# A change to a kernel

A Trainium2 kernel in Tile for eight cores. Each change is traced through the code before it is run; then its result is given, and at the end why.

## The inputs

From the reference program:

~~~python
kernel_name = 'mk_seq_preln_d1_jaxref_r4_333e51'
~~~

The reference program's inputs, by name, type and shape, before any split over the cores:

~~~text
L0_attn_u: bfloat16 [8, 1024, 256]
L0_attn_W_in: bfloat16 [2088, 256]
L0_attn_conv_w: bfloat16 [544, 1, 4]
L0_attn_conv_b: bfloat16 [544]
L0_attn_dt_bias: bfloat16 [8]
L0_attn_A_log: bfloat16 [8]
L0_attn_D_param: bfloat16 [8]
L0_attn_ln_gamma: bfloat16 [512]
L0_attn_ln_beta: bfloat16 [512]
L0_attn_W_gate: bfloat16 [512, 512]
L0_attn_b_gate: bfloat16 [512]
L0_attn_W_out: bfloat16 [256, 1024]
L0_ffn_W_fc: bfloat16 [1024, 256]
L0_ffn_ln_w: bfloat16 [1024]
L0_ffn_ln_b: bfloat16 [1024]
L0_ffn_W_proj: bfloat16 [256, 1024]
~~~

## The kernel

This version passes the check below.

~~~python
import contextlib
import concourse.bass as bass
from concourse import mybir
from concourse.kernels.custom_comms.operand import get_peer_info
from concourse.libnrt import ArmIdentity
BF = mybir.dt.bfloat16
F32 = mybir.dt.float32
ALU = mybir.AluOpType
AF = mybir.ActivationFunctionType
P = 128
T = 1024
NT = 8
D = 256
DI = 512
H = 8
N = 16
HID = 1024
def input_shard_spec():
    return {"L0_attn_u": (("core_a", "core_b", "hbm"), None, None)}
def kernel(tc, ins, outs):
    nc = tc.nc
    V, S, G, PE, SP = nc.vector, nc.scalar, nc.gpsimd, nc.tensor, nc.sync
    MM = PE.matmul
    u = ins["L0_attn_u"]
    W_in = ins["L0_attn_W_in"]
    conv_w = ins["L0_attn_conv_w"]
    conv_b = ins["L0_attn_conv_b"]
    out = outs[0]
    X = mybir.AxisListType.X
    with contextlib.ExitStack() as es:
        per = es.enter_context(tc.sbuf_pool(name="per", bufs=1))
        wk = es.enter_context(tc.sbuf_pool(name="wk", bufs=2))
        pbig = es.enter_context(tc.psum_pool(name="pbig", bufs=3))
        psm = es.enter_context(tc.psum_pool(name="psm", bufs=2))
        early = contextlib.ExitStack()
        pa = early.enter_context(tc.sbuf_pool(name="pa", bufs=1))
        wk3 = early.enter_context(tc.sbuf_pool(name="wk3", bufs=3))
        def pt(name, shape, dt=BF):
            return per.tile(shape, dt, name=name)
        def pe_(name, shape, dt=BF):
            return pa.tile(shape, dt, name=name)
        def row(ap1d):
            return ap1d.unsqueeze(0).broadcast_to((P, ap1d.shape[0]))
        S.preload_act_table_set("natural_log_exp_and_others")
        U = pt("U", [P, NT, D])
        for q in range(4):
            SP.dma_start(out=U[:, q * 2:(q + 1) * 2, :], in_=u[0, q * 256:(q + 1) * 256, :].rearrange("(i p) d -> p i d", p=P))
        WbT = pe_("WbT", [P, 2, 48])
        SP.dma_start_transpose(out=WbT[:], in_=W_in[2040:2088, :])
        WxT = pe_("WxT", [P, 2, DI])
        SP.dma_start_transpose(out=WxT[:], in_=W_in[1536:2048, :])
        cwbc = pe_("cwbc", [P, 32, 4])
        S.dma_start(out=cwbc[:].rearrange("p c k -> p (c k)"), in_=row(conv_w[DI:DI + 32, 0, :].rearrange("c k -> (c k)")))
        brow = pe_("brow", [P, 552])
        V.memset(brow[:].bitcast(F32), 0.0)
        S.dma_start(out=brow[0:1, 0:544], in_=conv_b[:].unsqueeze(0))
        S.dma_start(out=brow[0:1, 544:552], in_=ins["L0_attn_dt_bias"][:].unsqueeze(0))
        alog = pt("alog", [P, H])
        S.dma_start(out=alog[:], in_=row(ins["L0_attn_A_log"][:]))
        cw = pe_("cw", [P, 4, 4])
        S.dma_start(out=cw[:], in_=conv_w[0:DI, 0, :].rearrange("(b p) k -> p b k", p=P))
        WzT = pe_("WzT", [P, 2, 1024])
        SP.dma_start_transpose(out=WzT[:, :, DI:2 * DI], in_=W_in[DI:2 * DI, :])
        SP.dma_start_transpose(out=WzT[:, :, 0:DI], in_=W_in[0:DI, :])
        vr = pt("vr", [P, P])
        V.memset(vr[:].bitcast(F32), 0.0)
        r0 = 0
        for nm, n in (("L0_attn_ln_gamma", 4), ("L0_attn_ln_beta", 4), ("L0_attn_b_gate", 4), ("L0_ffn_ln_w", 8), ("L0_ffn_ln_b", 8)):
            SP.dma_start(out=vr[r0:r0 + n, :], in_=ins[nm][:].rearrange("(b p) -> b p", p=P))
            r0 += n
        dpar = pt("dpar", [P, H])
        SP.dma_start(out=dpar[:], in_=row(ins["L0_attn_D_param"][:]))
        WfT = pt("WfT", [P, 2, HID])
        SP.dma_start_transpose(out=WfT[:], in_=ins["L0_ffn_W_fc"][:, :])
        WpT = pt("WpT", [P, 8, D])
        SP.dma_start_transpose(out=WpT[:], in_=ins["L0_ffn_W_proj"][:, :])
        WgT = pt("WgT", [P, 4, DI])
        SP.dma_start_transpose(out=WgT[:], in_=ins["L0_attn_W_gate"][:, :])
        WoT = pt("WoT", [P, 8, D])
        SP.dma_start_transpose(out=WoT[:], in_=ins["L0_attn_W_out"][:, :])
        onesb = pt("onesb", [P, P])
        G.memset(onesb[:], 1.0)
        ident = pt("ident", [P, P])
        G.affine_select(ident[:], onesb[:], pattern=[[-1, P]], compare_op=ALU.is_equal, fill=0.0, base=0, channel_multiplier=1)
        epsb = pt("epsb", [P, 1], F32)
        G.memset(epsb[:], 1e-5)
        mhalf = pt("mhalf", [P, 2], F32)
        G.memset(mhalf[:], -0.5)
        onesf = pt("onesf", [P, P], F32)
        G.memset(onesf[:], 1.0)
        T80 = pe_("T80", [P, NT, 80])
        G.memset(T80[:].rearrange("p a b -> p (a b)").bitcast(F32), 0.0)
        tri = pe_("tri", [P, P], F32)
        G.affine_select(tri[:], onesf[:], pattern=[[1, P]], compare_op=ALU.is_ge, fill=0.0, base=0, channel_multiplier=-1)
        W4 = pe_("W4", [P, 2, 4, 40])
        G.memset(W4[:].rearrange("p a b c -> p (a b c)").bitcast(F32), 0.0)
        xnT = pe_("xnT", [P, 2, 3 + T])
        V.memset(xnT[:, :, 0:3], 0.0)
        mv1 = pt("mv1", [P, NT, 2], F32)
        lv1 = pt("lv1", [P, NT], F32)
        rs1 = pt("rs1", [P, NT], F32)
        for hf in range(2):
            tp = psm.tile([P, 2, 512], BF, name="sm")
            sl4 = slice(hf * 4, hf * 4 + 4)
            for ii in range(4):
                i = hf * 4 + ii
                st = wk.tile([P, 6], F32, name="bnst")
                V.bn_stats(st[:], U[:, i, :])
                V.bn_aggr(mv1[:, i, :], st[:])
            S.activation(lv1[:, sl4], mv1[:, sl4, 1], AF.Ln, bias=epsb[:])
            S.activation(rs1[:, sl4], lv1[:, sl4], AF.Exp, scale=-0.5)
            for ii in range(4):
                i = hf * 4 + ii
                xn = wk.tile([P, D], BF, name="xn", bufs=4)
                V.tensor_scalar(xn[:], U[:, i, :], mv1[:, i, 0:1], rs1[:, i:i + 1], op0=ALU.subtract, op1=ALU.mult)
                for dk in range(2):
                    PE.transpose(tp[:, dk, ii * P:(ii + 1) * P], xn[:, dk * P:(dk + 1) * P], ident[:])
            S.copy(xnT[:, :, 3 + hf * 512:3 + (hf + 1) * 512], tp[:])
            if hf == 0:
                for dk in range(2):
                    V.tensor_tensor(W4[:, dk, :, 0:32], WbT[:, dk, 8:40].unsqueeze(1).broadcast_to((P, 4, 32)),
                                    cwbc[:].rearrange("p c k -> p k c"), op=ALU.mult)
                V.tensor_copy(W4[:, :, 3, 32:40], WbT[:, :, 40:48])
        cwf = pe_("cwf", [P, 4, 4], F32)
        G.tensor_copy(cwf[:], cw[:])
        hmask = pt("hmask", [P, H], F32)
        G.affine_select(hmask[:], onesf[:, 0:H], pattern=[[-N, H]], compare_op=ALU.is_ge, fill=0.0, base=0, channel_multiplier=1)
        G.affine_select(hmask[:], hmask[:], pattern=[[N, H]], compare_op=ALU.is_ge, fill=0.0, base=N - 1, channel_multiplier=-1)
        sel = []
        for nm, bases in (("selv", (0, 8)), ("selc", (64, 72))):
            parts = []
            for j, b0 in enumerate(bases):
                t = pt(f"{nm}{j}", [P, H], F32)
                G.affine_select(t[:], onesf[:, 0:H], pattern=[[-1, H]], compare_op=ALU.is_equal, fill=0.0, base=-b0, channel_multiplier=1)
                parts.append(t)
            G.tensor_tensor(parts[0][:], parts[0][:], parts[1][:], op=ALU.add)
            sel.append(parts[0])
        selv, selc = sel
        lsel = pt("lsel", [P, 2], F32)
        G.affine_select(lsel[:, 0:1], onesf[:, 0:1], pattern=[[0, 1]], compare_op=ALU.is_ge, fill=0.0, base=-64, channel_multiplier=1)
        G.affine_select(lsel[:, 1:2], onesf[:, 0:1], pattern=[[0, 1]], compare_op=ALU.is_ge, fill=0.0, base=15, channel_multiplier=-1)
        BC80 = pe_("BC80", [P, 2, NT, 80])
        G.memset(BC80[:].rearrange("p a b c -> p (a b c)").bitcast(F32), 0.0)
        diag = pe_("diag", [P, 4, 4, P])
        for b in range(4):
            for k in range(4):
                G.tensor_scalar(diag[:, b, k, :], ident[:], cwf[:, b, k:k + 1], None, op0=ALU.mult)
        dI = pe_("dI", [P, H, P])
        G.tensor_tensor(dI[:], ident[:].unsqueeze(1).broadcast_to((P, H, P)), dpar[:].unsqueeze(2).broadcast_to((P, H, P)), op=ALU.mult)
        bmask = pe_("bmask", [P, H, 64])
        G.tensor_copy(bmask[:], hmask[:].unsqueeze(2).broadcast_to((P, H, 64)))
        bcp = psm.tile([P, NT, 40], F32, name="sm")
        for i in range(NT):
            MM(bcp[:, i, :], onesb[:], brow[:, 512:552], start=True, stop=False)
            for k in range(4):
                for dk in range(2):
                    MM(bcp[:, i, :], xnT[:, dk, i * P + k:i * P + k + P], W4[:, dk, k, :], start=False, stop=(k == 3 and dk == 1))
        bcs = pe_("bcs", [P, NT, 40], F32)
        V.tensor_copy(bcs[:], bcp[:])
        c3 = lambda name, dt=F32: per.tile([P, NT, H], dt, name=name)
        dtx = bcs[:, :, 32:40]
        ab = c3("ab")
        V.scalar_tensor_tensor(ab[:], dtx, -1.0, dtx, op0=ALU.mult, op1=ALU.max)
        ee = c3("ee")
        aneg = per.tile([P, H], F32, name="aneg")
        S.activation(aneg[:], alog[:], AF.Exp)
        S.activation(ee[:], ab[:], AF.Exp, scale=-1.0)
        sl = c3("sl")
        S.activation(sl[:], ee[:], AF.Ln, bias=1.0)
        dt = c3("dt")
        V.scalar_tensor_tensor(dt[:], dtx, 0.0, sl[:], op0=ALU.max, op1=ALU.add)
        a = c3("a")
        V.scalar_tensor_tensor(a[:], dt[:], -1.0, aneg[:].unsqueeze(1).broadcast_to((P, NT, H)), op0=ALU.mult, op1=ALU.mult)
        dtc = c3("dtc")
        V.tensor_scalar(dtc[:], dt[:], 1e-19, None, op0=ALU.max)
        lnd = c3("lnd")
        S.activation(lnd[:], dtc[:], AF.Ln)
        xpT = pe_("xpT", [P, 4, 3 + T])
        V.memset(xpT[:, :, 0:3], 0.0)
        x0T = pe_("x0T", [P, 4, T])
        mlpT = pt("mlpT", [P, 4, T])
        def proj(wcol, Wt):
            pp = pbig.tile([P, T], F32, name="big")
            for hf in range(2):
                for dk in range(2):
                    MM(pp[:, hf * 512:(hf + 1) * 512], Wt[:, dk, wcol:wcol + P], xnT[:, dk, 3 + hf * 512:3 + (hf + 1) * 512], start=(dk == 0), stop=(dk == 1))
            return pp
        for b in range(2):
            pp = proj(b * P, WxT)
            S.copy(xpT[:, b, 3:3 + T], pp[:])
        cump = psm.tile([P, 2, NT * H], F32, name="sm")
        MM(cump[:, 0, :], tri[:], a[:].rearrange("p c h -> p (c h)"), start=True, stop=True)
        MM(cump[:, 1, :], onesf[:], a[:].rearrange("p c h -> p (c h)"), start=True, stop=True)
        cum = c3("cum")
        V.tensor_copy(cum[:], cump[:, 0, :].rearrange("p (c h) -> p c h", h=H))
        wv = c3("wv")
        V.tensor_tensor(wv[:], lnd[:], cum[:], op=ALU.subtract)
        V.tensor_copy(T80[:, :, 0:8], cum[:])
        V.tensor_tensor(T80[:, :, 8:16], cum[:], T80[:, :, 0:8], op=ALU.subtract)
        V.tensor_copy(T80[:, :, 64:72], wv[:])
        V.tensor_tensor(T80[:, :, 72:80], wv[:], T80[:, :, 64:72], op=ALU.subtract)
        pp = proj(2 * P, WxT)
        S.copy(xpT[:, 2, 3:3 + T], pp[:])
        hlp = psm.tile([80, T], BF, name="sm")
        for c in range(NT):
            PE.transpose(hlp[:, c * P:(c + 1) * P], T80[:, c, :], ident[:])
        pp = proj(3 * P, WxT)
        HL = pe_("HL", [80, T])
        V.tensor_copy(HL[:], hlp[:])
        L = pe_("L", [80, T])
        V.tensor_scalar(L[:], HL[:], lsel[0:80, 0:1], lsel[0:80, 1:2], op0=ALU.mult, op1=ALU.add)
        R = pe_("R", [80, H, T])
        for h in range(H):
            (G if h in (2, 5) else V).tensor_scalar(R[:, h, :], HL[:], selv[0:80, h:h + 1], selc[0:80, h:h + 1], op0=ALU.mult, op1=ALU.add)
        S.copy(xpT[:, 3, 3:3 + T], pp[:])
        tot = c3("tot")
        V.tensor_copy(tot[:], cump[:, 1, :].rearrange("p (c h) -> p c h", h=H))
        we = c3("we")
        V.tensor_tensor(we[:], wv[:], tot[:], op=ALU.add)
        tsel = c3("tsel")
        V.tensor_tensor(tsel[:], tot[:], hmask[:].unsqueeze(1).broadcast_to((P, NT, H)), op=ALU.mult)
        dsum = pt("dsum", [P, NT], F32)
        V.tensor_reduce(dsum[:], tsel[:], op=ALU.add, axis=X)
        ecum = c3("ecum", BF)
        S.activation(ecum[:], cum[:], AF.Exp)
        wend = c3("wend", BF)
        S.activation(wend[:], we[:], AF.Exp)
        dec = pt("dec", [P, NT], F32)
        S.activation(dec[:], dsum[:], AF.Exp)
        sg = pe_("sg", [P, NT, 32], F32)
        S.activation(sg[:], bcs[:, :, 0:32], AF.Exp, scale=-1.0)
        S.activation(sg[:], sg[:], AF.Ln, bias=1.0)
        S.activation(sg[:], sg[:], AF.Exp, scale=-1.0)
        BC = pe_("BC", [P, NT, 32])
        V.tensor_tensor(BC[:], bcs[:, :, 0:32], sg[:], op=ALU.mult)
        for j in range(2):
            V.tensor_copy(BC80[:, j, :, 0:N], BC[:, :, j * N:(j + 1) * N])
        Bw = pe_("Bw", [P, NT, H, N])
        Cw = pe_("Cw", [P, NT, H, N])
        for dst, o, wgt in ((Cw, N, ecum), (Bw, 0, wend)):
            G.tensor_tensor(dst[:], BC[:, :, o:o + N].unsqueeze(2).broadcast_to((P, NT, H, N)), wgt[:].unsqueeze(3).broadcast_to((P, NT, H, N)), op=ALU.mult)
        E = pe_("E", [P, NT, H, P])
        bT = pe_("bT", [80, 2, T])
        CwT = pe_("CwT", [P, T])
        CB = pe_("CB", [P, NT, P])
        def epexp(c):
            ep = pbig.tile([P, T], F32, name="big")
            for j in range(2):
                MM(ep[:, j * 512:(j + 1) * 512], L[:, c * P:(c + 1) * P], R[:, j * 4:(j + 1) * 4, c * P:(c + 1) * P], start=True, stop=True)
            S.activation(E[:, c].rearrange("p h t -> p (h t)"), ep[:], AF.Exp)
            G.affine_select(E[:, c], E[:, c], pattern=[[0, H], [1, P]], compare_op=ALU.is_ge, fill=0.0, base=0, channel_multiplier=-1)
        def mulM(c):
            V.tensor_tensor(E[:, c], E[:, c], CB[:, c, :].unsqueeze(1).broadcast_to((P, H, P)), op=ALU.mult)
        def x0proj(b):
            pp = proj(DI + b * P, WzT)
            S.copy(x0T[:, b, :], pp[:])
        x0proj(0)
        epexp(0)
        for j in range(2):
            tp = psm.tile([80, T], BF, name="sm")
            for c in range(NT):
                PE.transpose(tp[:, c * P:(c + 1) * P], BC80[:, j, c, :], ident[:])
            V.tensor_copy(bT[:, j, :], tp[:])
        epexp(1)
        x0proj(1)
        epexp(2)
        for g in range(2):
            cbp = psm.tile([P, 4, P], F32, name="sm")
            for cc in range(4):
                c = g * 4 + cc
                MM(cbp[:, cc, :], bT[:, 0, c * P:(c + 1) * P], bT[:, 1, c * P:(c + 1) * P], start=True, stop=True)
            V.tensor_copy(CB[:, g * 4:(g + 1) * 4, :], cbp[:])
        epexp(3)
        mulM(0)
        mulM(1)
        x0proj(2)
        epexp(4)
        mulM(2)
        tp = psm.tile([P, T], BF, name="sm")
        for c in range(NT):
            PE.transpose(tp[:, c * P:(c + 1) * P], Cw[:, c].rearrange("p h n -> p (h n)"), ident[:])
        V.tensor_copy(CwT[:], tp[:])
        epexp(5)
        mulM(3)
        x0proj(3)
        epexp(6)
        mulM(4)
        epexp(7)
        vp = psm.tile([P, P], BF, name="sm")
        PE.transpose(vp[:], vr[:], ident[:])
        vecf = pt("vecf", [P, 28], F32)
        V.tensor_copy(vecf[:], vp[:, 0:28])
        hbg = pt("hbg", [P, 4], F32)
        V.tensor_scalar(hbg[:], vecf[:, 8:12], 0.5, None, op0=ALU.mult)
        asum = pt("asum", [P, 2, 2], F32)
        thr = pt("thr", [P, 4], F32)
        lo = pe_("lo", [P, 2048])
        Wq = pt("Wq", [P, 8, D + 1])
        lbt = pe_("lbt", [P, 8, P])
        bsum = pt("bsum", [P, D], F32)
        wsm = pt("wsm", [P, D], F32)
        def quant_abs(w):
            flat = (WfT, WpT)[w][:].rearrange("p a b -> p (a b)")
            for j in range(2):
                S.activation(lo[:, j * 1024:(j + 1) * 1024], flat[:, j * 1024:(j + 1) * 1024], AF.Abs, accum_out=asum[:, w, j:j + 1])
        def quant_thr():
            gp = psm.tile([P, 2], F32, name="sm")
            for j in range(2):
                MM(gp[:], onesf[:], asum[:, :, j], start=(j == 0), stop=(j == 1))
            V.tensor_scalar(thr[:, 0:2], gp[:], 1.0 / (HID * D), 1e-6, op0=ALU.mult, op1=ALU.add)
            V.tensor_scalar(thr[:, 0:2], thr[:, 0:2], 0.5, None, op0=ALU.mult)
            V.tensor_scalar(thr[:, 2:4], thr[:, 0:2], -1.0, None, op0=ALU.mult)
        def quant_w(w):
            flat = (WfT, WpT)[w][:].rearrange("p a b -> p (a b)")
            V.tensor_scalar(lo[:], flat, thr[:, 2 + w:3 + w], None, op0=ALU.is_lt)
            V.tensor_scalar(flat, flat, thr[:, w:w + 1], None, op0=ALU.is_gt)
            V.tensor_tensor(flat, flat, lo[:], op=ALU.subtract)
        def quant_sums():
            G.tensor_copy(lbt[:], vecf[:, 20:28].unsqueeze(2).broadcast_to((P, 8, P)))
            G.memset(Wq[:, :, D:D + 1], 1.0)
            for hb in range(8):
                G.tensor_scalar(Wq[:, hb, 0:D], WpT[:, hb, :], vecf[:, 12 + hb:13 + hb], None, op0=ALU.mult)
        def quant_sums2():
            bp = psm.tile([P, D], F32, name="sm")
            for hb in range(8):
                MM(bp[:], lbt[:, hb, :], WpT[:, hb, :], start=(hb == 0), stop=(hb == 7))
            S.copy(bsum[:], bp[:])
            wsp = psm.tile([P, D], F32, name="sm")
            for hb in range(8):
                MM(wsp[:], onesb[:], Wq[:, hb, 0:D], start=(hb == 0), stop=(hb == 7))
            S.copy(wsm[:], wsp[:])
        def QUANT(c):
            if c == 0:
                quant_abs(0)
                quant_abs(1)
            elif c == 1:
                quant_thr()
                quant_w(1)
            elif c == 2:
                quant_sums()
                quant_w(0)
            elif c == 3:
                V.tensor_scalar(WoT[:, 4:8, :].rearrange("p a b -> p (a b)"), WoT[:, 4:8, :].rearrange("p a b -> p (a b)"), 0.5, None, op0=ALU.mult)
            elif c == 4:
                quant_sums2()
        xs = pe_("xs", [P, NT, DI])
        ynT = pt("ynT", [P, 4, T])
        mvy = pt("mvy", [P, NT, 2], F32)
        rsy = pt("rsy", [P, NT, 3], F32)
        Sst = pe_("Sst", [P, DI], F32)
        Sbds = [None] * NT
        def conv(i):
            xp = psm.tile([P, DI], F32, name="sm")
            MM(xp[:], onesb[:], brow[:, 0:512], start=True, stop=False)
            for b in range(4):
                for k in range(4):
                    MM(xp[:, b * P:(b + 1) * P], xpT[:, b, i * P + k:i * P + k + P], diag[:, b, k, :], start=False, stop=(b == 3 and k == 3))
            S.activation(xs[:, i, :], xp[:], AF.Silu)
        def state(c):
            sp = psm.tile([P, DI], F32, name="sm")
            MM(sp[:], Bw[:, c].rearrange("p h n -> p (h n)"), xs[:, c, :], start=True, stop=True)
            if c == 0:
                V.tensor_copy(Sst[:], sp[:])
            else:
                V.scalar_tensor_tensor(Sst[:], Sst[:], dec[:, c:c + 1], sp[:], op0=ALU.mult, op1=ALU.add)
            Sbds[c] = wk3.tile([P, H, 64], BF, name="Sbd")
            G.tensor_tensor(Sbds[c][:], Sst[:].rearrange("p (h q) -> p h q", h=H), bmask[:], op=ALU.mult)
        def zproj(b, hf):
            pz = pbig.tile([P, 512], F32, name="big")
            for dk in range(2):
                MM(pz[:], WzT[:, dk, b * P:(b + 1) * P], xnT[:, dk, 3 + hf * 512:3 + (hf + 1) * 512], start=(dk == 0), stop=(dk == 1))
            zs = wk3.tile([P, 512], BF, name="zs")
            S.activation(zs[:], pz[:], AF.Silu)
            V.tensor_tensor(mlpT[:, b, hf * 512:(hf + 1) * 512], x0T[:, b, hf * 512:(hf + 1) * 512], zs[:], op=ALU.mult)
        def yout(c):
            yp = pbig.tile([P, DI], F32, name="big")
            if c > 0:
                MM(yp[:], CwT[:, c * P:(c + 1) * P], Sbds[c - 1][:].rearrange("p h q -> p (h q)"), start=True, stop=False)
            for h in range(H):
                sl_ = slice(h * 64, (h + 1) * 64)
                MM(yp[:, sl_], E[:, c, h, :], xs[:, c, sl_], start=(c == 0), stop=False)
                MM(yp[:, sl_], dI[:, h, :], xs[:, c, sl_], start=False, stop=(c == 0 or h == H - 1))
            st = wk.tile([P, 6], F32, name="bnst")
            V.bn_stats(st[:], yp[:])
            V.bn_aggr(mvy[:, c, :], st[:])
            V.tensor_scalar(rsy[:, c, 0:1], mvy[:, c, 1:2], 1e-5, None, op0=ALU.add)
            G.tensor_tensor(rsy[:, c, 1:2], rsy[:, c, 0:1], mhalf[:, 0:1], op=ALU.pow)
            V.scalar_tensor_tensor(rsy[:, c, 2:3], mvy[:, c, 0:1], -1.0, rsy[:, c, 1:2], op0=ALU.mult, op1=ALU.mult)
            yn = wk.tile([P, DI], BF, name="yn")
            S.activation(yn[:], yp[:], AF.Identity, scale=rsy[:, c, 1:2], bias=rsy[:, c, 2:3])
            SP.dma_start_transpose(out=ynT[:, :, c * P:(c + 1) * P], in_=yn[:])
        y2 = [pt(f"y2{hf}", [P, 4, 512]) for hf in range(2)]
        def affine(hf):
            ts = slice(hf * 512, (hf + 1) * 512)
            for b in range(4):
                V.tensor_scalar(ynT[:, b, ts], ynT[:, b, ts], vecf[:, b:b + 1], vecf[:, 4 + b:5 + b], op0=ALU.mult, op1=ALU.add)
        def gate(hf, ob):
            ts = slice(hf * 512, (hf + 1) * 512)
            gp = pbig.tile([P, 512], F32, name="big")
            for kb in range(4):
                MM(gp[:], WgT[:, kb, ob * P:(ob + 1) * P], ynT[:, kb, ts], start=(kb == 0), stop=(kb == 3))
            th = wk.tile([P, 512], BF, name="th")
            S.activation(th[:], gp[:], AF.Tanh, bias=hbg[:, ob:ob + 1], scale=0.5)
            V.scalar_tensor_tensor(y2[hf][:, ob, :], th[:], 1.0, ynT[:, ob, ts], op0=ALU.add, op1=ALU.mult)
        conv(0)
        mulM(5)
        state(0)
        zproj(0, 0)
        conv(1)
        mulM(6)
        state(1)
        zproj(0, 1)
        mulM(7)
        for c in range(NT):
            if c + 2 < NT:
                conv(c + 2)
                if c + 2 < NT - 1:
                    state(c + 2)
                zproj((c + 2) // 2, c % 2)
            yout(c)
            QUANT(c)
            if c == 5:
                affine(0)
                gate(0, 0)
            elif c == 6:
                gate(0, 1)
                gate(0, 2)
            elif c == 7:
                gate(0, 3)
        X1 = pt("X1", [P, NT, D], F32)
        xn2T = pt("xn2T", [P, 2, T])
        mv2 = pt("mv2", [P, NT, 2], F32)
        rs2 = pt("rs2", [P, NT, 2], F32)
        def outp(i):
            hf, ii = i // 4, i % 4
            op = pbig.tile([P, D], F32, name="big")
            for kb in range(8):
                lh = mlpT[:, kb, i * P:(i + 1) * P] if kb < 4 else y2[hf][:, kb - 4, ii * P:(ii + 1) * P]
                MM(op[:], lh, WoT[:, kb, :], start=(kb == 0), stop=(kb == 7))
            V.tensor_tensor(X1[:, i, :], op[:], U[:, i, :], op=ALU.add)
            st = wk.tile([P, 6], F32, name="bnst")
            V.bn_stats(st[:], X1[:, i, :])
            V.bn_aggr(mv2[:, i, :], st[:])
            V.tensor_scalar(rs2[:, i, 0:1], mv2[:, i, 1:2], 1e-5, None, op0=ALU.add)
            G.tensor_tensor(rs2[:, i, 1:2], rs2[:, i, 0:1], mhalf[:, 0:1], op=ALU.pow)
            xn = wk.tile([P, D], BF, name="xn", bufs=4)
            V.tensor_scalar(xn[:], X1[:, i, :], mv2[:, i, 0:1], rs2[:, i, 1:2], op0=ALU.subtract, op1=ALU.mult)
            G.tensor_tensor(X1[:, i, :], X1[:, i, :], bsum[:], op=ALU.add)
            return xn
        def tpose(hf, xns):
            tp = psm.tile([P, 2, 512], BF, name="sm")
            for ii, xn in enumerate(xns):
                for dk in range(2):
                    PE.transpose(tp[:, dk, ii * P:(ii + 1) * P], xn[:, dk * P:(dk + 1) * P], ident[:])
            S.copy(xn2T[:, :, hf * 512:(hf + 1) * 512], tp[:])
        xa = [outp(i) for i in range(4)]
        affine(1)
        gate(1, 0)
        gate(1, 1)
        tpose(0, xa)
        gate(1, 2)
        gate(1, 3)
        xb = [outp(i) for i in range(4, 8)]
        early.close()
        pl = es.enter_context(tc.sbuf_pool(name="pl", bufs=1, reuse_waits="tile"))
        hTs = [pl.tile([P, 8, 512], BF, name=f"hT{hf}") for hf in range(2)]
        hT2s = [pl.tile([P, 8, 512], BF, name=f"hTq{hf}") for hf in range(2)]
        mine = [pl.tile([P, 2, D], BF, name=f"mine{q}") for q in range(4)]
        every = [pl.tile([P, 8, 2, D], BF, name=f"every{q}") for q in range(4)]
        fl = lambda t: t[:].rearrange("p r i d -> p r (i d)")
        def fc(hf):
            ts = slice(hf * 512, (hf + 1) * 512)
            hT, hT2 = hTs[hf], hT2s[hf]
            for hb in range(8):
                fp = pbig.tile([P, 512], F32, name="big")
                for dk in range(2):
                    MM(fp[:], WfT[:, dk, hb * P:(hb + 1) * P], xn2T[:, dk, ts], start=(dk == 0), stop=(dk == 1))
                S.activation(hT[:, hb, :], fp[:], AF.Gelu)
                (G if hb in (0, 3) else V).tensor_tensor(hT2[:, hb, :], hT[:, hb, :], hT[:, hb, :], op=ALU.mult)
        def fproj(q):
            hf = q // 2
            pp = pbig.tile([P, 2, 512], F32, name="big")
            for j in range(2):
                ii = (2 * q + j) % 4
                tk = slice(ii * P, (ii + 1) * P)
                for hb in range(8):
                    MM(pp[:, j, 0:D + 1], hTs[hf][:, hb, tk], Wq[:, hb, :], start=(hb == 0), stop=(hb == 7))
                for hb in range(8):
                    MM(pp[:, j, D + 1:D + 2], hT2s[hf][:, hb, tk], onesb[:, 0:1], start=(hb == 0), stop=(hb == 7))
            m2 = wk.tile([P, 6, 2], F32, name="m2")
            V.tensor_scalar(m2[:, 0, :], pp[:, :, D], 1.0 / HID, None, op0=ALU.mult)
            V.tensor_tensor(m2[:, 1, :], m2[:, 0, :], m2[:, 0, :], op=ALU.mult)
            V.scalar_tensor_tensor(m2[:, 2, :], pp[:, :, D + 1], 1.0 / HID, m2[:, 1, :], op0=ALU.mult, op1=ALU.subtract)
            V.tensor_scalar(m2[:, 3, :], m2[:, 2, :], 0.0, 1e-5, op0=ALU.max, op1=ALU.add)
            G.tensor_tensor(m2[:, 4, :], m2[:, 3, :], mhalf[:], op=ALU.pow)
            V.scalar_tensor_tensor(m2[:, 5, :], m2[:, 0, :], -1.0, m2[:, 4, :], op0=ALU.mult, op1=ALU.mult)
            for j in range(2):
                i = 2 * q + j
                t2 = wk.tile([P, D], F32, name="t2")
                V.scalar_tensor_tensor(t2[:], wsm[:], m2[:, 5, j:j + 1], X1[:, i, :], op0=ALU.mult, op1=ALU.add)
                V.scalar_tensor_tensor(mine[q][:, j, :], pp[:, j, 0:D], m2[:, 4, j:j + 1], t2[:], op0=ALU.mult, op1=ALU.add)
        by_logical = {a.logical: a for a in (ArmIdentity(k, n=128) for k in range(128))}
        def peer_of(arm):
            return get_peer_info(arm.pa, by_logical[arm.logical - arm.logical % 8].pa)
        with tc.collective(replica_groups=[list(range(8))], shared_outs=[fl(e) for e in every], sems=4) as cc:
            def send(q):
                for arm in tc.SwitchCoreId([mybir.EngineType.Pool], n=128):
                    r = arm.logical % 8
                    n = bin(peer_of(arm).peer_dma_mask).count("1") if r else 0
                    if r:
                        to = peer_of(arm)
                        cc.remote_dma(fl(every[q])[:, r, :], mine[q][:].rearrange("p i d -> p (i d)"), remote_sem=cc.sems[q],
                                      pid=to.peer_pid, routing_id=to.peer_routing_id, dma_engine_mask=to.peer_dma_mask)
                    else:
                        if q == 0:
                            cc.wait_entry_barrier(synchronizes=[fl(every[0])])
                        got = sum(bin(peer_of(by_logical[arm.logical + k]).peer_dma_mask).count("1") for k in range(1, 8))
                        cc.wait_inc(cc.sems[q], got, acquire=[fl(every[q])])
            fc(0)
            tpose(1, xb)
            fproj(0)
            send(0)
            fc(1)
            fproj(1)
            send(1)
            for q in (2, 3):
                fproj(q)
                send(q)
            pid = SP.partition_id()
            with tc.If(pid == 0):
                for q in range(4):
                    for j in range(2):
                        i = 2 * q + j
                        SP.dma_start(out=out[0, i * P:(i + 1) * P, :], in_=mine[q][:, j, :])
                        SP.dma_start(out=out[1:8, i * P:(i + 1) * P, :].rearrange("r p d -> p r d"), in_=every[q][:, 1:8, j, :])
~~~

## The check

Each version is built for the chip and then run in the instruction-level simulator with its race detector on. The run must end, and the outputs must be finite and agree with the reference within bounds. A version can fail by a data race, a semaphore race, a deadlock, NaN or inf, wrong values, a read of memory that it has not written, or a refusal by the build. The simulator fills memory that was never written with NaN and refuses most reads of bytes that still belong to an earlier tile. Tile gives a tile its slot at its first write; tiles of one tag take their slots in the order in which the code first writes them, while other ready work may be reordered; a deadlock over slots is found when the kernel is built. The race detector takes semaphore waits and drains, with what follows from them, as order. Queue order serves between TensorE's matmuls and transposes, except in the row-tile case below; on another engine it does not order a compute instruction's write after an earlier compute instruction's read, whatever the distance. It also counts as data races, when nothing orders them, two engines on one PSUM bank and 32-partition quadrant, reads included; two matmuls from different row tiles of one tiling mode into one bank and quadrant; and two Pool instructions in which different Q7 cores both read or both write the same 16 partitions, the cores being counted from each operand's start partition. A wait on an engine's compute instruction covers its earlier compute instructions. Most reads of SBUF or PSUM bytes last written under another tensor's name are refused, padding included.

## Change 1, to the kernel above

~~~diff
--- before.py
+++ after.py
@@ -15,6 +15,7 @@
 H = 8
 N = 16
 HID = 1024
+PIECES = (2, 2, 2, 1, 1)
 def input_shard_spec():
     return {"L0_attn_u": (("core_a", "core_b", "hbm"), None, None)}
 def kernel(tc, ins, outs):
@@ -92,35 +93,40 @@
         G.memset(T80[:].rearrange("p a b -> p (a b)").bitcast(F32), 0.0)
         tri = pe_("tri", [P, P], F32)
         G.affine_select(tri[:], onesf[:], pattern=[[1, P]], compare_op=ALU.is_ge, fill=0.0, base=0, channel_multiplier=-1)
-        W4 = pe_("W4", [P, 2, 4, 40])
-        G.memset(W4[:].rearrange("p a b c -> p (a b c)").bitcast(F32), 0.0)
+        W4 = pe_("W4", [P, 2, 4, 32])
         xnT = pe_("xnT", [P, 2, 3 + T])
         V.memset(xnT[:, :, 0:3], 0.0)
         mv1 = pt("mv1", [P, NT, 2], F32)
         lv1 = pt("lv1", [P, NT], F32)
         rs1 = pt("rs1", [P, NT], F32)
+        nm1 = pt("nm1", [P, 4], F32)
         for hf in range(2):
-            tp = psm.tile([P, 2, 512], BF, name="sm")
             sl4 = slice(hf * 4, hf * 4 + 4)
             for ii in range(4):
                 i = hf * 4 + ii
-                st = wk.tile([P, 6], F32, name="bnst")
+                st = wk.tile([P, 6], F32, name="bnst", bufs=4)
                 V.bn_stats(st[:], U[:, i, :])
                 V.bn_aggr(mv1[:, i, :], st[:])
             S.activation(lv1[:, sl4], mv1[:, sl4, 1], AF.Ln, bias=epsb[:])
             S.activation(rs1[:, sl4], lv1[:, sl4], AF.Exp, scale=-0.5)
+            if hf == 0:
+                G.tensor_tensor(nm1[:], mv1[:, 0:4, 0], rs1[:, 0:4], op=ALU.mult)
+                G.tensor_scalar(nm1[:], nm1[:], -1.0, None, op0=ALU.mult)
+        for hf in range(2):
+            tp = psm.tile([P, 2, 512], BF, name="sm")
             for ii in range(4):
                 i = hf * 4 + ii
-                xn = wk.tile([P, D], BF, name="xn", bufs=4)
-                V.tensor_scalar(xn[:], U[:, i, :], mv1[:, i, 0:1], rs1[:, i:i + 1], op0=ALU.subtract, op1=ALU.mult)
+                xn = wk.tile([P, D], BF, name="xn", bufs=8)
+                if hf == 0:
+                    S.activation(xn[:], U[:, i, :], AF.Identity, scale=rs1[:, i:i + 1], bias=nm1[:, i:i + 1])
+                else:
+                    V.tensor_scalar(xn[:], U[:, i, :], mv1[:, i, 0:1], rs1[:, i:i + 1], op0=ALU.subtract, op1=ALU.mult)
                 for dk in range(2):
                     PE.transpose(tp[:, dk, ii * P:(ii + 1) * P], xn[:, dk * P:(dk + 1) * P], ident[:])
-            S.copy(xnT[:, :, 3 + hf * 512:3 + (hf + 1) * 512], tp[:])
-            if hf == 0:
-                for dk in range(2):
-                    V.tensor_tensor(W4[:, dk, :, 0:32], WbT[:, dk, 8:40].unsqueeze(1).broadcast_to((P, 4, 32)),
-                                    cwbc[:].rearrange("p c k -> p k c"), op=ALU.mult)
-                V.tensor_copy(W4[:, :, 3, 32:40], WbT[:, :, 40:48])
+            (S.copy if hf else V.tensor_copy)(xnT[:, :, 3 + hf * 512:3 + (hf + 1) * 512], tp[:])
+        for dk in range(2):
+            V.tensor_tensor(W4[:, dk, :, :], WbT[:, dk, 8:40].unsqueeze(1).broadcast_to((P, 4, 32)),
+                            cwbc[:].rearrange("p c k -> p k c"), op=ALU.mult)
         cwf = pe_("cwf", [P, 4, 4], F32)
         G.tensor_copy(cwf[:], cw[:])
         hmask = pt("hmask", [P, H], F32)
@@ -144,21 +150,20 @@
         diag = pe_("diag", [P, 4, 4, P])
         for b in range(4):
             for k in range(4):
-                G.tensor_scalar(diag[:, b, k, :], ident[:], cwf[:, b, k:k + 1], None, op0=ALU.mult)
+                V.tensor_scalar(diag[:, b, k, :], ident[:], cwf[:, b, k:k + 1], None, op0=ALU.mult)
         dI = pe_("dI", [P, H, P])
         G.tensor_tensor(dI[:], ident[:].unsqueeze(1).broadcast_to((P, H, P)), dpar[:].unsqueeze(2).broadcast_to((P, H, P)), op=ALU.mult)
         bmask = pe_("bmask", [P, H, 64])
         G.tensor_copy(bmask[:], hmask[:].unsqueeze(2).broadcast_to((P, H, 64)))
-        bcp = psm.tile([P, NT, 40], F32, name="sm")
+        dtp = psm.tile([P, NT, H], F32, name="sm")
         for i in range(NT):
-            MM(bcp[:, i, :], onesb[:], brow[:, 512:552], start=True, stop=False)
-            for k in range(4):
-                for dk in range(2):
-                    MM(bcp[:, i, :], xnT[:, dk, i * P + k:i * P + k + P], W4[:, dk, k, :], start=False, stop=(k == 3 and dk == 1))
-        bcs = pe_("bcs", [P, NT, 40], F32)
-        V.tensor_copy(bcs[:], bcp[:])
+            MM(dtp[:, i, :], onesb[:], brow[:, 544:552], start=True, stop=False)
+            for dk in range(2):
+                MM(dtp[:, i, :], xnT[:, dk, i * P + 3:i * P + 3 + P], WbT[:, dk, 40:48], start=False, stop=(dk == 1))
+        dts = pe_("dts", [P, NT, H], F32)
+        V.tensor_copy(dts[:], dtp[:])
+        dtx = dts[:]
         c3 = lambda name, dt=F32: per.tile([P, NT, H], dt, name=name)
-        dtx = bcs[:, :, 32:40]
         ab = c3("ab")
         V.scalar_tensor_tensor(ab[:], dtx, -1.0, dtx, op0=ALU.mult, op1=ALU.max)
         ee = c3("ee")
@@ -177,14 +182,22 @@
         S.activation(lnd[:], dtc[:], AF.Ln)
         xpT = pe_("xpT", [P, 4, 3 + T])
         V.memset(xpT[:, :, 0:3], 0.0)
-        x0T = pe_("x0T", [P, 4, T])
         mlpT = pt("mlpT", [P, 4, T])
+        x0T = mlpT
         def proj(wcol, Wt):
             pp = pbig.tile([P, T], F32, name="big")
             for hf in range(2):
                 for dk in range(2):
                     MM(pp[:, hf * 512:(hf + 1) * 512], Wt[:, dk, wcol:wcol + P], xnT[:, dk, 3 + hf * 512:3 + (hf + 1) * 512], start=(dk == 0), stop=(dk == 1))
             return pp
+        bcp = psm.tile([P, NT, 32], F32, name="sm")
+        for i in range(NT):
+            MM(bcp[:, i, :], onesb[:], brow[:, 512:544], start=True, stop=False)
+            for k in range(4):
+                for dk in range(2):
+                    MM(bcp[:, i, :], xnT[:, dk, i * P + k:i * P + k + P], W4[:, dk, k, :], start=False, stop=(k == 3 and dk == 1))
+        bcs = pe_("bcs", [P, NT, 32], F32)
+        V.tensor_copy(bcs[:], bcp[:])
         for b in range(2):
             pp = proj(b * P, WxT)
             S.copy(xpT[:, b, 3:3 + T], pp[:])
@@ -208,10 +221,15 @@
         HL = pe_("HL", [80, T])
         V.tensor_copy(HL[:], hlp[:])
         L = pe_("L", [80, T])
-        V.tensor_scalar(L[:], HL[:], lsel[0:80, 0:1], lsel[0:80, 1:2], op0=ALU.mult, op1=ALU.add)
+        S.activation(L[:], hlp[:], AF.Identity, scale=lsel[0:80, 0:1], bias=lsel[0:80, 1:2])
         R = pe_("R", [80, H, T])
-        for h in range(H):
-            (G if h in (2, 5) else V).tensor_scalar(R[:, h, :], HL[:], selv[0:80, h:h + 1], selc[0:80, h:h + 1], op0=ALU.mult, op1=ALU.add)
+        for hf in range(2):
+            ts = slice(hf * 512, (hf + 1) * 512)
+            for h in range(H):
+                if h == 5:
+                    S.activation(R[:, h, ts], HL[:, ts], AF.Identity, scale=selv[0:80, h:h + 1], bias=selc[0:80, h:h + 1])
+                else:
+                    (G if h in (2, 7) else V).tensor_scalar(R[:, h, ts], HL[:, ts], selv[0:80, h:h + 1], selc[0:80, h:h + 1], op0=ALU.mult, op1=ALU.add)
         S.copy(xpT[:, 3, 3:3 + T], pp[:])
         tot = c3("tot")
         V.tensor_copy(tot[:], cump[:, 1, :].rearrange("p (c h) -> p c h", h=H))
@@ -228,11 +246,11 @@
         dec = pt("dec", [P, NT], F32)
         S.activation(dec[:], dsum[:], AF.Exp)
         sg = pe_("sg", [P, NT, 32], F32)
-        S.activation(sg[:], bcs[:, :, 0:32], AF.Exp, scale=-1.0)
+        S.activation(sg[:], bcs[:], AF.Exp, scale=-1.0)
         S.activation(sg[:], sg[:], AF.Ln, bias=1.0)
         S.activation(sg[:], sg[:], AF.Exp, scale=-1.0)
         BC = pe_("BC", [P, NT, 32])
-        V.tensor_tensor(BC[:], bcs[:, :, 0:32], sg[:], op=ALU.mult)
+        V.tensor_tensor(BC[:], bcs[:], sg[:], op=ALU.mult)
         for j in range(2):
             V.tensor_copy(BC80[:, j, :, 0:N], BC[:, :, j * N:(j + 1) * N])
         Bw = pe_("Bw", [P, NT, H, N])
@@ -295,7 +313,7 @@
         asum = pt("asum", [P, 2, 2], F32)
         thr = pt("thr", [P, 4], F32)
         lo = pe_("lo", [P, 2048])
-        Wq = pt("Wq", [P, 8, D + 1])
+        Wq = pt("Wq", [P, 8, D + 4])
         lbt = pe_("lbt", [P, 8, P])
         bsum = pt("bsum", [P, D], F32)
         wsm = pt("wsm", [P, D], F32)
@@ -319,7 +337,7 @@
             G.tensor_copy(lbt[:], vecf[:, 20:28].unsqueeze(2).broadcast_to((P, 8, P)))
             G.memset(Wq[:, :, D:D + 1], 1.0)
             for hb in range(8):
-                G.tensor_scalar(Wq[:, hb, 0:D], WpT[:, hb, :], vecf[:, 12 + hb:13 + hb], None, op0=ALU.mult)
+                V.tensor_scalar(Wq[:, hb, 0:D], WpT[:, hb, :], vecf[:, 12 + hb:13 + hb], None, op0=ALU.mult)
         def quant_sums2():
             bp = psm.tile([P, D], F32, name="sm")
             for hb in range(8):
@@ -380,7 +398,7 @@
                 sl_ = slice(h * 64, (h + 1) * 64)
                 MM(yp[:, sl_], E[:, c, h, :], xs[:, c, sl_], start=(c == 0), stop=False)
                 MM(yp[:, sl_], dI[:, h, :], xs[:, c, sl_], start=False, stop=(c == 0 or h == H - 1))
-            st = wk.tile([P, 6], F32, name="bnst")
+            st = wk.tile([P, 6], F32, name="bnst", bufs=4)
             V.bn_stats(st[:], yp[:])
             V.bn_aggr(mvy[:, c, :], st[:])
             V.tensor_scalar(rsy[:, c, 0:1], mvy[:, c, 1:2], 1e-5, None, op0=ALU.add)
@@ -428,6 +446,7 @@
             elif c == 7:
                 gate(0, 3)
         X1 = pt("X1", [P, NT, D], F32)
+        every = [pt(f"every{q}", [P, 7, n, D]) for q, n in enumerate(PIECES)]
         xn2T = pt("xn2T", [P, 2, T])
         mv2 = pt("mv2", [P, NT, 2], F32)
         rs2 = pt("rs2", [P, NT, 2], F32)
@@ -438,14 +457,13 @@
                 lh = mlpT[:, kb, i * P:(i + 1) * P] if kb < 4 else y2[hf][:, kb - 4, ii * P:(ii + 1) * P]
                 MM(op[:], lh, WoT[:, kb, :], start=(kb == 0), stop=(kb == 7))
             V.tensor_tensor(X1[:, i, :], op[:], U[:, i, :], op=ALU.add)
-            st = wk.tile([P, 6], F32, name="bnst")
+            st = wk.tile([P, 6], F32, name="bnst", bufs=4)
             V.bn_stats(st[:], X1[:, i, :])
             V.bn_aggr(mv2[:, i, :], st[:])
             V.tensor_scalar(rs2[:, i, 0:1], mv2[:, i, 1:2], 1e-5, None, op0=ALU.add)
             G.tensor_tensor(rs2[:, i, 1:2], rs2[:, i, 0:1], mhalf[:, 0:1], op=ALU.pow)
-            xn = wk.tile([P, D], BF, name="xn", bufs=4)
+            xn = wk.tile([P, D], BF, name="xn", bufs=8)
             V.tensor_scalar(xn[:], X1[:, i, :], mv2[:, i, 0:1], rs2[:, i, 1:2], op0=ALU.subtract, op1=ALU.mult)
-            G.tensor_tensor(X1[:, i, :], X1[:, i, :], bsum[:], op=ALU.add)
             return xn
         def tpose(hf, xns):
             tp = psm.tile([P, 2, 512], BF, name="sm")
@@ -465,8 +483,7 @@
         pl = es.enter_context(tc.sbuf_pool(name="pl", bufs=1, reuse_waits="tile"))
         hTs = [pl.tile([P, 8, 512], BF, name=f"hT{hf}") for hf in range(2)]
         hT2s = [pl.tile([P, 8, 512], BF, name=f"hTq{hf}") for hf in range(2)]
-        mine = [pl.tile([P, 2, D], BF, name=f"mine{q}") for q in range(4)]
-        every = [pl.tile([P, 8, 2, D], BF, name=f"every{q}") for q in range(4)]
+        mine = [pl.tile([P, n, D], BF, name=f"mine{q}") for q, n in enumerate(PIECES)]
         fl = lambda t: t[:].rearrange("p r i d -> p r (i d)")
         def fc(hf):
             ts = slice(hf * 512, (hf + 1) * 512)
@@ -478,38 +495,41 @@
                 S.activation(hT[:, hb, :], fp[:], AF.Gelu)
                 (G if hb in (0, 3) else V).tensor_tensor(hT2[:, hb, :], hT[:, hb, :], hT[:, hb, :], op=ALU.mult)
         def fproj(q):
-            hf = q // 2
-            pp = pbig.tile([P, 2, 512], F32, name="big")
-            for j in range(2):
-                ii = (2 * q + j) % 4
+            n, i0 = PIECES[q], sum(PIECES[:q])
+            hf = i0 // 4
+            pp = pbig.tile([P, n, 512], F32, name="big")
+            for j in range(n):
+                ii = (i0 + j) % 4
                 tk = slice(ii * P, (ii + 1) * P)
                 for hb in range(8):
-                    MM(pp[:, j, 0:D + 1], hTs[hf][:, hb, tk], Wq[:, hb, :], start=(hb == 0), stop=(hb == 7))
+                    MM(pp[:, j, D + 1:D + 2], hT2s[hf][:, hb, tk], onesb[:, 0:1], start=(hb == 0), stop=(hb == 7))
                 for hb in range(8):
-                    MM(pp[:, j, D + 1:D + 2], hT2s[hf][:, hb, tk], onesb[:, 0:1], start=(hb == 0), stop=(hb == 7))
-            m2 = wk.tile([P, 6, 2], F32, name="m2")
-            V.tensor_scalar(m2[:, 0, :], pp[:, :, D], 1.0 / HID, None, op0=ALU.mult)
+                    MM(pp[:, j, 0:D + 1], hTs[hf][:, hb, tk], Wq[:, hb, 0:D + 1], start=(hb == 0), stop=(hb == 7))
+                G.tensor_tensor(X1[:, i0 + j, :], X1[:, i0 + j, :], bsum[:], op=ALU.add)
+            m2 = wk.tile([P, 4, n], F32, name="m2")
+            V.tensor_scalar(m2[:, 0, :], pp[:, :, D], -1.0 / HID, None, op0=ALU.mult)
             V.tensor_tensor(m2[:, 1, :], m2[:, 0, :], m2[:, 0, :], op=ALU.mult)
             V.scalar_tensor_tensor(m2[:, 2, :], pp[:, :, D + 1], 1.0 / HID, m2[:, 1, :], op0=ALU.mult, op1=ALU.subtract)
-            V.tensor_scalar(m2[:, 3, :], m2[:, 2, :], 0.0, 1e-5, op0=ALU.max, op1=ALU.add)
-            G.tensor_tensor(m2[:, 4, :], m2[:, 3, :], mhalf[:], op=ALU.pow)
-            V.scalar_tensor_tensor(m2[:, 5, :], m2[:, 0, :], -1.0, m2[:, 4, :], op0=ALU.mult, op1=ALU.mult)
-            for j in range(2):
-                i = 2 * q + j
+            V.tensor_scalar(m2[:, 2, :], m2[:, 2, :], 0.0, 1e-5, op0=ALU.max, op1=ALU.add)
+            G.tensor_tensor(m2[:, 3, :], m2[:, 2, :], mhalf[:, 0:n], op=ALU.pow)
+            t2s = []
+            for j in range(n):
                 t2 = wk.tile([P, D], F32, name="t2")
-                V.scalar_tensor_tensor(t2[:], wsm[:], m2[:, 5, j:j + 1], X1[:, i, :], op0=ALU.mult, op1=ALU.add)
-                V.scalar_tensor_tensor(mine[q][:, j, :], pp[:, j, 0:D], m2[:, 4, j:j + 1], t2[:], op0=ALU.mult, op1=ALU.add)
+                V.scalar_tensor_tensor(t2[:], wsm[:], m2[:, 0, j:j + 1], pp[:, j, 0:D], op0=ALU.mult, op1=ALU.add)
+                t2s.append(t2)
+            for j in range(n):
+                V.scalar_tensor_tensor(mine[q][:, j, :], t2s[j][:], m2[:, 3, j:j + 1], X1[:, i0 + j, :], op0=ALU.mult, op1=ALU.add)
         by_logical = {a.logical: a for a in (ArmIdentity(k, n=128) for k in range(128))}
         def peer_of(arm):
             return get_peer_info(arm.pa, by_logical[arm.logical - arm.logical % 8].pa)
-        with tc.collective(replica_groups=[list(range(8))], shared_outs=[fl(e) for e in every], sems=4) as cc:
+        with tc.collective(replica_groups=[list(range(8))], shared_outs=[fl(e) for e in every], sems=len(PIECES)) as cc:
             def send(q):
                 for arm in tc.SwitchCoreId([mybir.EngineType.Pool], n=128):
                     r = arm.logical % 8
                     n = bin(peer_of(arm).peer_dma_mask).count("1") if r else 0
                     if r:
                         to = peer_of(arm)
-                        cc.remote_dma(fl(every[q])[:, r, :], mine[q][:].rearrange("p i d -> p (i d)"), remote_sem=cc.sems[q],
+                        cc.remote_dma(fl(every[q])[:, r - 1, :], mine[q][:].rearrange("p i d -> p (i d)"), remote_sem=cc.sems[q],
                                       pid=to.peer_pid, routing_id=to.peer_routing_id, dma_engine_mask=to.peer_dma_mask)
                     else:
                         if q == 0:
@@ -523,13 +543,13 @@
             fc(1)
             fproj(1)
             send(1)
-            for q in (2, 3):
+            for q in range(2, len(PIECES)):
                 fproj(q)
                 send(q)
             pid = SP.partition_id()
             with tc.If(pid == 0):
-                for q in range(4):
-                    for j in range(2):
-                        i = 2 * q + j
+                for q, n in enumerate(PIECES):
+                    for j in range(n):
+                        i = sum(PIECES[:q]) + j
                         SP.dma_start(out=out[0, i * P:(i + 1) * P, :], in_=mine[q][:, j, :])
-                        SP.dma_start(out=out[1:8, i * P:(i + 1) * P, :].rearrange("r p d -> p r d"), in_=every[q][:, 1:8, j, :])
+                        SP.dma_start(out=out[1:8, i * P:(i + 1) * P, :].rearrange("r p d -> p r d"), in_=every[q][:, :, j, :])
~~~

### Trace

1. Hunks in order.
- `PIECES = (2, 2, 2, 1, 1)` is new.
- `W4` shrinks to [P,2,4,32] and loses its memset.
- `nm1` is new. The normalisation loop is split, `bnst` gets 4 buffers and `xn` gets 8. Half 0 of `xn` moves to ScalarE, and one `xnT` copy moves to VectorE.
- `diag` moves to VectorE.
- `bcp` is split into `dtp`/`dts` [P,8,8] and a later `bcp`/`bcs` [P,8,32].
- `x0T = mlpT` replaces an 8 KiB tile.
- `L` is read from `hlp` on ScalarE. `R` is made in halves on three engines.
- `Wq` is widened to D+4.
- `every` moves from pool `pl` to pool `per`, with 7 slots instead of 8.
- The `bsum` add moves into `fproj`, whose algebra and matmul order change.
- There are five semaphores instead of four, and the output loop follows `PIECES`.

2. `W4` without its memset: are all read bytes written? The two `V.tensor_tensor(W4[:, dk, :, :], ...)` cover dk 0 and 1, four taps and 32 columns. Every read is `W4[:, dk, k, :]`, so coverage is complete. `WbT[:, dk, 40:48]`, now the moving operand of `dtp`, comes from the transposing DMA of 48 rows.

3. Normalisation on ScalarE: `scale=rs1`, `bias=nm1`, with nm1 = -(mean·rstd), gives (u-mean)·rstd. GpSimd writes `nm1` from SBUF operands, and both instructions use the same partitions. Eight `xn` slots hold all eight tiles, and `xa` plus `xb` later also make eight. The `bnst` calls all say 4.

4. `dtp`: for i=0 the bias matmul starts columns 0:8 and two more accumulate; i=7 does columns 56:64. Each group ends before the next start. The Trainium skill's PSUM page says a start clears bits over the bank, not data, so finished groups survive. The tap is offset +3, which is k=3 of the old `W4[:, :, 3, 32:40]`. `bcp` then does four taps for 32 columns, with bias from 512:544. The sums are the same as before.

5. Slots of tag `sm` (two): tp, tp, dtp, bcp, cump, hlp. `cump` is held until the `tot` copy. `hlp` takes the other slot, freed by the `bcs` copy. The next `sm` tile is the `BC80` transpose, written after both `L` and `tot` in the code. No wait points backward. PSUM totals 3×2 banks for `big` plus 2 for `sm`, which is eight.

6. `L` from `hlp`: ScalarE may read bf16 from PSUM, and `lsel` is an SBUF scale and bias. VectorE also reads that bank for `HL`, so two engines meet there; Tile serialises a same-bank pair within one tensor. `R`: GpSimd takes h=2 and 7, ScalarE takes 5, and VectorE takes the rest. The two 512-column halves cover all T.

7. `x0T = mlpT`: `x0proj(b)` writes all of block b. `zproj(b, hf)` then multiplies its half in place, reading and writing identical addresses. All four `x0proj` calls precede `zproj(0, 0)`, and `outp` reads the finished product.

8. `fproj`: q=0 has i0=0, n=2; q=2 has i0=4, hf=1; q=3 has i0=6, ii=2; q=4 has i0=7, ii=3. All eight row blocks are used once. Column D+1 is completed first, then 0:D+1 starts; only bits are cleared, so column D+1 keeps its data. With m0=-mean, t2 = wsm·(-mean)+pp, and mine = t2·rstd + X1. X1 has had `bsum` added once, so the algebra matches. Two `t2` tiles are live for n=2 and there are two slots. `Wq` is read only in 0:D+1 and 0:D, all of it written.

9. Collective: senders r=1..7 write slot r-1, and the output reads seven slots into rows 1:8. `sems=len(PIECES)` gives five for q=0..4. `acquire` names each `every[q]`. The barrier still names only `every[0]`; `every` no longer lies over the closed pool. The Trainium skill does not say how many collective semaphores may be taken.

10. Space: `every` is now alive with the early pools. Bytes per partition of `per`:
- five tiles of 4096 (U, WfT, WpT, WgT, WoT): 20480
- vr, onesb, ident, onesf: 1280
- twelve fp32 c3 tiles and two bf16: 3328
- mlpT, ynT, y2, X1: 32768
- Wq 8·260·2 = 4160
- bsum and wsm: 2048
- xn2T: 4096
- every 7·8·512 = 28672
- small ones padded to 32: about 1088

The sum is 97920.

11. `wk`: bnst 128, xn 8·512 = 4096, yn 2048, th 2048, m2 64, t2 2048, sum 10432. `wk3`: 3·(1024+1024) = 6144.

12. `pa`:
- WbT 192, WxT 2048, cwbc 256, brow 1120, cw 32, WzT 4096: 7744
- T80 1280, tri 512, W4 512, xnT 4128, cwf 64: to 14240
- BC80 2560, diag 4096, dI 2048, bmask 1024: to 23968
- dts 256, bcs 1024, xpT 8224: to 33472
- HL 2048, L 2048, R 16384, sg 1024, BC 512: to 55488
- Bw 2048, Cw 2048, E 16384, bT 4096, CwT 2048, CB 2048: to 84160
- lo 4096, lbt 2048, xs 8192, Sst 2048: 100544

13. Total: 97920 + 10432 + 6144 + 100544 = 215040 bytes. The skill's SBUF page gives 224 KiB active less 16 KiB of descriptor scratch, about 208 KiB, which is 212992. The excess is 2048 bytes. Does padding explain it? Padding is below 1 KiB in all, so no. Does `x0T` offset it? It is already gone from the sum. Before the change `every` lay in `pl`, opened after `early.close()`, and the total was near 192 KiB. `every` is in `per`, opened before `pa` and closed after it, so its bytes cannot be the early ones if pools keep separate regions.

14. Weighing: dataflow, order, banks and shapes all close. The one count that does not close is the SBUF peak, about 2 KiB above the usable figure, and it would be met at build before anything runs. What remains uncertain is the exact reserve and whether the allocator could place the late-written `every` in bytes freed by `early`. The forecast is a refusal for space, with a substantial chance of a pass.

Verdict before the run: the build refuses it (chance of passing: 46 in 100).

### Result

The version was refused by the build.

~~~text
ValueError: Not enough space for pool "wk3" with 6 kb per partition, max_allocated=0 in MemoryType.SB. There was 3.84375 kb per partition left
Pool allocated at kernel.py:46
~~~

## Why change 1 failed

Another version passed the same check. Against the failing version:

~~~diff
--- before.py
+++ after.py
@@ -116,7 +116,7 @@
             tp = psm.tile([P, 2, 512], BF, name="sm")
             for ii in range(4):
                 i = hf * 4 + ii
-                xn = wk.tile([P, D], BF, name="xn", bufs=8)
+                xn = wk.tile([P, D], BF, name="xn", bufs=6)
                 if hf == 0:
                     S.activation(xn[:], U[:, i, :], AF.Identity, scale=rs1[:, i:i + 1], bias=nm1[:, i:i + 1])
                 else:
@@ -312,7 +312,7 @@
         V.tensor_scalar(hbg[:], vecf[:, 8:12], 0.5, None, op0=ALU.mult)
         asum = pt("asum", [P, 2, 2], F32)
         thr = pt("thr", [P, 4], F32)
-        lo = pe_("lo", [P, 2048])
+        lo = pe_("lo", [P, 1024])
         Wq = pt("Wq", [P, 8, D + 4])
         lbt = pe_("lbt", [P, 8, P])
         bsum = pt("bsum", [P, D], F32)
@@ -320,7 +320,7 @@
         def quant_abs(w):
             flat = (WfT, WpT)[w][:].rearrange("p a b -> p (a b)")
             for j in range(2):
-                S.activation(lo[:, j * 1024:(j + 1) * 1024], flat[:, j * 1024:(j + 1) * 1024], AF.Abs, accum_out=asum[:, w, j:j + 1])
+                S.activation(lo[:], flat[:, j * 1024:(j + 1) * 1024], AF.Abs, accum_out=asum[:, w, j:j + 1])
         def quant_thr():
             gp = psm.tile([P, 2], F32, name="sm")
             for j in range(2):
@@ -330,9 +330,11 @@
             V.tensor_scalar(thr[:, 2:4], thr[:, 0:2], -1.0, None, op0=ALU.mult)
         def quant_w(w):
             flat = (WfT, WpT)[w][:].rearrange("p a b -> p (a b)")
-            V.tensor_scalar(lo[:], flat, thr[:, 2 + w:3 + w], None, op0=ALU.is_lt)
-            V.tensor_scalar(flat, flat, thr[:, w:w + 1], None, op0=ALU.is_gt)
-            V.tensor_tensor(flat, flat, lo[:], op=ALU.subtract)
+            for j in range(2):
+                part = flat[:, j * 1024:(j + 1) * 1024]
+                V.tensor_scalar(lo[:], part, thr[:, 2 + w:3 + w], None, op0=ALU.is_lt)
+                V.tensor_scalar(part, part, thr[:, w:w + 1], None, op0=ALU.is_gt)
+                V.tensor_tensor(part, part, lo[:], op=ALU.subtract)
         def quant_sums():
             G.tensor_copy(lbt[:], vecf[:, 20:28].unsqueeze(2).broadcast_to((P, 8, P)))
             G.memset(Wq[:, :, D:D + 1], 1.0)
@@ -462,7 +464,7 @@
             V.bn_aggr(mv2[:, i, :], st[:])
             V.tensor_scalar(rs2[:, i, 0:1], mv2[:, i, 1:2], 1e-5, None, op0=ALU.add)
             G.tensor_tensor(rs2[:, i, 1:2], rs2[:, i, 0:1], mhalf[:, 0:1], op=ALU.pow)
-            xn = wk.tile([P, D], BF, name="xn", bufs=8)
+            xn = wk.tile([P, D], BF, name="xn", bufs=6)
             V.tensor_scalar(xn[:], X1[:, i, :], mv2[:, i, 0:1], rs2[:, i, 1:2], op0=ALU.subtract, op1=ALU.mult)
             return xn
         def tpose(hf, xns):
~~~

The rule comes from the message: pool `wk3` must fit in what the pools still open leave per partition. It needs 6 KiB (3 buffers of `Sbd` and `zs`, 1024 bytes each), and 3.84375 KiB is left, so 2208 bytes are missing.

The cause is `every = [pt(f"every{q}", [P, 7, n, D]) ...]`. `pt` allocates from `per`, which stays open beside `wk`, `pa` and `wk3`, so 7·8·256·2 = 28672 bytes now coexist with the early tiles. In the passing kernel `every` came from `pl`, opened after `early.close()`, and never met them. `xn` with `bufs=8` adds 2048 bytes. `x0T = mlpT` gives back 8192 and the smaller `W4` 128. The small remainder of the change is minor, and the net growth is about 22 KiB.

The repair leaves `every` in `per` and cuts elsewhere. `lo` at 1024 elements saves 2048 bytes and `xn` at `bufs=6` saves 1024, together 3072, which leaves 864 bytes. Neither cut alone reaches 2208. The edits in `quant_abs` and `quant_w` only make the halved `lo` usable, in two passes. This cures the shortage, since the bytes are really freed.

On a chip. The build refuses this version, so no program exists and nothing reaches a chip.

The trace in hindsight. Steps 10 to 13 decided it: the per-pool sums, recounted, stand at 97920, 10432, 6144 and 100544, total 215040, which is 2048 above the 212992 of the skill's SBUF page. The message's shortfall is 2208, so 160 bytes are not explained by the printed tiles.

One false number, in step 13: "the total was near 192 KiB". Recounted the same way, the earlier total is 215040 − 22464 = 192576 bytes, about 188 KiB.

The result settles step 14's doubt: the late-written `every` is not placed in bytes freed by `early`. The usable-size guess of step 13 holds to within those 160 bytes. The trace named no second fault.

To carry over. When a change moves a buffer from a pool opened after others close into one that stays open throughout, add up in bytes all the pools open together, including raised `bufs`, against the usable SBUF per partition.
